# A change to a kernel

A Trainium2 kernel in Tile for eight cores. Each change is traced through the code before it is run; then its result is given, and at the end why.

## The inputs

From the reference program:

~~~python
kernel_name = 'mk_xattn_seq_d2_seqx_r4_41b850'
~~~

The reference program's inputs, by name, type and shape, before any split over the cores:

~~~text
x: bfloat16 [8, 512, 256]
ctx_1024: bfloat16 [8, 1024, 256]
L0_xattn_W_qkv: bfloat16 [768, 256]
L0_xattn_b_qkv: bfloat16 [768]
L0_xattn_W_o: bfloat16 [256, 256]
L0_xattn_b_o: bfloat16 [256]
L0_xattn_ln_gamma: bfloat16 [256]
L0_xattn_ln_beta: bfloat16 [256]
L1_xattn_Wq: bfloat16 [256, 256]
L1_xattn_bq: bfloat16 [256]
L1_xattn_Wk: bfloat16 [256, 256]
L1_xattn_bk: bfloat16 [256]
L1_xattn_Wv: bfloat16 [256, 256]
L1_xattn_bv: bfloat16 [256]
L1_xattn_Wo: bfloat16 [256, 256]
L1_xattn_bo: bfloat16 [256]
L1_xattn_ln_gamma: bfloat16 [256]
L1_xattn_ln_beta: bfloat16 [256]
~~~

## The kernel

This version passes the check below. Lines that stand in the diff are not repeated here, as marked.

~~~python
import concourse.bass as bass
# ... lines 2 to 336 stand in the diff
~~~

## The check

Each version is built for the chip and then run in the instruction-level simulator with its race detector on. The run must end, and the outputs must be finite and agree with the reference within bounds. A version can fail by a data race, a semaphore race, a deadlock, NaN or inf, wrong values, a read of memory that it has not written, or a refusal by the build. The simulator fills memory that was never written with NaN and refuses most reads of bytes that still belong to an earlier tile. Tile gives a tile its slot at its first write; tiles of one tag take their slots in the order in which the code first writes them, while other ready work may be reordered; a deadlock over slots is found when the kernel is built.

## Change 1, to the kernel above

~~~diff
--- before.py
+++ after.py
@@ -2,335 +2,406 @@
 from concourse import mybir
 BF = mybir.dt.bfloat16
 F32 = mybir.dt.float32
+I32 = mybir.dt.int32
 ALU = mybir.AluOpType
 ACTF = mybir.ActivationFunctionType
 AX = mybir.AxisListType
+ET = mybir.EngineType
 ALL8 = ("core_a", "core_b", "hbm")
 GROUPS = [list(range(8))]
+TWO_ONES = 1.003662109375
 def input_shard_spec():
     return {"x": (ALL8, None, None), "ctx_1024": (ALL8, None, None)}
 def kernel(tc, ins, outs):
+    from contextlib import ExitStack
+    import struct
     nc = tc.nc
     P = 128
-    NQT, NKT = 4, 8
-    QB = 256
-    from contextlib import ExitStack
+    NQT, NKT, QB = 4, 8, 256
+    two_ones = struct.unpack("<f", struct.pack("<I", 0x3F803F80))[0]
+    V, A, G, T, S = nc.vector, nc.scalar, nc.gpsimd, nc.tensor, nc.sync
     with ExitStack() as es:
         const = es.enter_context(tc.tile_pool(name="const", bufs=1))
         work = es.enter_context(tc.tile_pool(name="work", bufs=2))
         pp = es.enter_context(tc.tile_pool(name="pp", bufs=6))
         psS = es.enter_context(tc.tile_pool(name="psS", bufs=2, space=bass.MemoryType.PSUM))
-        psA = es.enter_context(tc.tile_pool(name="psA", bufs=2, space=bass.MemoryType.PSUM))
         psM = es.enter_context(tc.tile_pool(name="psM", bufs=2, space=bass.MemoryType.PSUM))
-        V, A, G, T, S = nc.vector, nc.scalar, nc.gpsimd, nc.tensor, nc.sync
+        es.enter_context(tc.manual_schedule(engines={ET.PE, ET.Activation, ET.DVE, ET.SP}))
+        ct = lambda shape, dt, name: const.tile(shape, dt, name=name)
+        wt = lambda shape, dt, name: work.tile(shape, dt, name=name, tag=name)
+        wqkv = [ct([P, 2, 256], BF, f"wqkv{i}") for i in range(3)]
+        wsrc = ins["L0_xattn_W_qkv"][:, :].rearrange("(t p) c -> p t c", p=P)
+        ctx = [ct([P, 4, 256], BF, f"ctx{i}") for i in range(2)]
+        csrc = ins["ctx_1024"][0, :, :].rearrange("(p t) c -> p t c", p=P)
+        xs = [ct([P, 2, 256], BF, f"xs{i}") for i in range(2)]
+        xsrc = ins["x"][0, :, :].rearrange("(p t) c -> p t c", p=P)
+        S.dma_start(out=ctx[0][:], in_=csrc[:, 0:4, :])
+        A.dma_start(out=wqkv[1][:], in_=wsrc[:, 2:4, :])
+        S.dma_start(out=xs[0][:], in_=xsrc[:, 0:2, :])
+        A.dma_start(out=wqkv[0][:], in_=wsrc[:, 0:2, :])
+        S.dma_start(out=ctx[1][:], in_=csrc[:, 4:8, :])
+        A.dma_start(out=wqkv[2][:], in_=wsrc[:, 4:6, :])
         A.preload_act_table_set("natural_log_exp_and_others")
-        wqkv = const.tile([P, 6, 256], BF, name="wqkv")
-        wsrc = ins["L0_xattn_W_qkv"][:, :].rearrange("(t p) c -> p t c", p=P)
-        ctx = const.tile([P, NKT, 256], BF, name="ctx")
-        csrc = ins["ctx_1024"][0, :, :].rearrange("(p t) c -> p t c", p=P)
-        xs = const.tile([P, NQT, 256], BF, name="xs")
-        xsrc = ins["x"][0, :, :].rearrange("(p t) c -> p t c", p=P)
-        S.dma_start(out=ctx[:, 0:4, :], in_=csrc[:, 0:4, :])
-        A.dma_start(out=wqkv[:, 2:4, :], in_=wsrc[:, 2:4, :])
-        S.dma_start(out=ctx[:, 4:8, :], in_=csrc[:, 4:8, :])
-        A.dma_start(out=wqkv[:, 0:2, :], in_=wsrc[:, 0:2, :])
-        S.dma_start(out=xs[:, :, :], in_=xsrc)
-        A.dma_start(out=wqkv[:, 4:6, :], in_=wsrc[:, 4:6, :])
-        ident = const.tile([P, P], BF, name="ident")
+        ident = ct([P, P], BF, "ident")
         G.memset(ident[:], 1.0)
         G.affine_select(out=ident[:], in_=ident[:], compare_op=ALU.is_equal, fill=0.0, base=0,
                         pattern=[[-1, P]], channel_multiplier=1)
-        brow = const.tile([32, P], BF, name="brow")
-        G.memset(brow[:], 0.0)
-        padv = lambda r: brow[r:r + 4, :].rearrange("g (j e) -> g j e", e=32)[:, :, 0:16]
-        hsrc = lambda ap: ap.rearrange("(g j d) -> g j d", j=4, d=16)
+        u32 = lambda ap: ap.bitcast(F32)
+        brow = ct([32, P], BF, "brow")
+        G.memset(u32(brow[:]), 0.0)
         bqkv = ins["L0_xattn_b_qkv"]
-        S.dma_start(out=padv(0), in_=hsrc(bqkv[0:256]))
-        S.dma_start(out=padv(4), in_=hsrc(bqkv[256:512]))
-        A.dma_start(out=padv(8), in_=hsrc(ins["L1_xattn_bq"][:]))
-        A.dma_start(out=padv(12), in_=hsrc(ins["L1_xattn_bk"][:]))
         csplit = lambda ap: ap.rearrange("(c p) -> c p", p=P)
-        S.dma_start(out=brow[16:18, :], in_=csplit(ins["L1_xattn_ln_gamma"][:]))
-        S.dma_start(out=brow[18:20, :], in_=csplit(ins["L1_xattn_ln_beta"][:]))
-        A.dma_start(out=brow[20:22, :], in_=csplit(bqkv[512:768]))
-        A.dma_start(out=brow[22:24, :], in_=csplit(ins["L1_xattn_bv"][:]))
-        wo0 = const.tile([P, 2, 256], BF, name="wo0")
-        S.dma_start(out=wo0[:], in_=ins["L0_xattn_W_o"][:, :].rearrange("(t p) c -> p t c", p=P))
-        w1 = {}
-        for n, eng in (("Wk", S), ("Wv", A), ("Wq", S), ("Wo", A)):
-            w1[n] = const.tile([P, 2, 256], BF, name="w1" + n)
-            eng.dma_start(out=w1[n][:], in_=ins["L1_xattn_" + n][:, :].rearrange("(t p) c -> p t c", p=P))
+        def padded_bias(row, src):
+            d = brow[row:row + 4, :]
+            s = src.rearrange("(a j e d) -> a e j d", a=2, j=4, e=2)
+            for a in range(2):
+                for e in range(2):
+                    r = row + 2 * a + e
+                    G.dma_start(out=brow[r:r + 1, :].rearrange("o (j e d) -> o j e d", e=2, d=16)[:, :, e, :], in_=s[a:a + 1, e, :, :])
+        padded_bias(0, bqkv[0:256])
+        G.dma_start(out=brow[8:10, :], in_=csplit(bqkv[256:512]))
+        wqT = [ct([P, 2, 2, 2, 4, 2, 16], BF, f"wqT{l}") for l in range(2)]
+        G.memset(u32(wqT[0][:].rearrange("p c a e j f d -> p (c a e j f d)")), 0.0)
+        vaug = [[ct([P, 16, 32], BF, f"vaug{l}_{k}") for k in range(NKT)] for l in range(2)]
+        for k in range(NKT):
+            G.memset(u32(vaug[0][k][:])[:, :, 8:16], two_ones)
+        padded_bias(4, ins["L1_xattn_bq"][:])
+        G.dma_start(out=brow[10:12, :], in_=csplit(ins["L1_xattn_bk"][:]))
+        G.dma_start(out=brow[16:18, :], in_=csplit(ins["L1_xattn_ln_gamma"][:]))
+        G.dma_start(out=brow[18:20, :], in_=csplit(ins["L1_xattn_ln_beta"][:]))
+        G.dma_start(out=brow[20:22, :], in_=csplit(bqkv[512:768]))
+        G.dma_start(out=brow[22:24, :], in_=csplit(ins["L1_xattn_bv"][:]))
+        S.dma_start(out=xs[1][:], in_=xsrc[:, 2:4, :])
+        wo = [ct([P, 2, 256], BF, f"wo{l}") for l in range(2)]
+        S.dma_start(out=wo[0][:], in_=ins["L0_xattn_W_o"][:, :].rearrange("(t p) c -> p t c", p=P))
+        w1 = {"Wo": wo[1]}
+        for n in ("Wk", "Wv", "Wq"):
+            w1[n] = ct([P, 2, 256], BF, "w1" + n)
+        for n in ("Wk", "Wv", "Wq", "Wo"):
+            S.dma_start(out=w1[n][:], in_=ins["L1_xattn_" + n][:, :].rearrange("(t p) c -> p t c", p=P))
         bc = {}
-        for n, key, eng in (("g0", "L0_xattn_ln_gamma", S), ("b0", "L0_xattn_ln_beta", A),
-                            ("bo0", "L0_xattn_b_o", S), ("bo1", "L1_xattn_bo", A)):
-            bc[n] = const.tile([P, 256], BF, name="bc_" + n)
-            eng.dma_start(out=bc[n][:], in_=ins[key][:].partition_broadcast(P))
-        eps = const.tile([P, 1], F32, name="eps")
-        V.memset(eps[:], 1e-5)
-        ones = const.tile([P, P], F32, name="ones")
+        for n, key in (("bo0", "L0_xattn_b_o"), ("g0", "L0_xattn_ln_gamma"), ("b0", "L0_xattn_ln_beta"), ("bo1", "L1_xattn_bo")):
+            bc[n] = ct([P, 256], BF, "bc_" + n)
+            S.dma_start(out=bc[n][:], in_=ins[key][:].partition_broadcast(P))
+        ones = ct([P, P], F32, "ones")
         G.memset(ones[:], 1.0)
-        def padded(name):
-            t = const.tile([P, 2, 4, 4, 32], BF, name=name)
-            G.memset(t[:], 0.0)
-            return t
-        wkT0, wqT0 = padded("wkT0"), padded("wqT0")
-        vaug = [const.tile([P, NKT, 16, 32], BF, name=f"vaug{l}") for l in range(2)]
+        G.memset(u32(wqT[1][:].rearrange("p c a e j f d -> p (c a e j f d)")), 0.0)
+        wop = [ct([P, 2, 4, 4, 32], BF, f"wop{l}") for l in range(2)]
         for l in range(2):
-            G.memset(vaug[l][:], 0.0)
-            G.memset(vaug[l][:, :, :, 16:17], 1.0)
-        wkT1, wqT1 = padded("wkT1"), padded("wqT1")
-        biasT = const.tile([P, 32], F32, name="biasT")
-        bps = psM.tile([P, 32], BF, name="bps", tag="m")
-        T.transpose(bps[:], brow[:], ident[0:32, 0:32])
-        V.tensor_copy(biasT[:], bps[:])
-        evac_i = [0]
-        def copy(out, in_, eng=None):
-            (eng or V).tensor_copy(out, in_) if eng is not A else A.copy(out, in_)
-        def transpose_in(src, ntile, name, engs):
-            dst = const.tile([P, 2, ntile * P], BF, name=name)
-            k = 0
-            for h0 in range(0, ntile, 4):
-                for c in range(2):
-                    ps = psS.tile([P, 4 * P], BF, name="tp", tag="s")
-                    for i in range(4):
-                        T.transpose(ps[:, i * P:(i + 1) * P], src[:, h0 + i, c * P:(c + 1) * P], ident[:])
-                    copy(dst[:, c, h0 * P:(h0 + 4) * P], ps[:], engs[k % len(engs)])
-                    k += 1
-            return dst
-        def wT_padded(src, off, dst, eng):
-            for c in range(2):
-                ps = psM.tile([P, 256], BF, name="wtp", tag="m")
+            G.memset(u32(wop[l][:].rearrange("p o g j e -> p (o g j e)")), 0.0)
+        for k in range(NKT):
+            G.memset(u32(vaug[1][k][:])[:, :, 8:16], two_ones)
+        biasT = ct([P, 32], F32, "biasT")
+        def copy(out, in_, eng):
+            A.copy(out, in_) if eng is A else eng.tensor_copy(out, in_)
+        ctxT = [ct([P, 2, 512], BF, f"ctxT{i}") for i in range(2)]
+        xT = [ct([P, 2, QB], BF, f"xT{i}") for i in range(2)]
+        kT = [[ct([P, 1024], BF, f"kT{l}_{a}") for a in range(2)] for l in range(2)]
+        qT = [[[ct([P, QB], BF, f"qT{l}_{b}_{g}") for g in range(4)] for b in range(2)] for l in range(2)]
+        def mtile(n, dt):
+            return psM.tile([P, n], dt, name="mt", tag="m")
+        def stile(n, dt):
+            return psS.tile([P, n], dt, name="st_", tag="s")
+        def t_ctx(i, c, eng, alloc=mtile):
+            ps = alloc(512, BF)
+            for k in range(4):
+                T.transpose(ps[:, k * P:(k + 1) * P], ctx[i][:, k, c * P:(c + 1) * P], ident[:])
+            copy(ctxT[i][:, c, :], ps[:], eng)
+        def t_x(i, eng, alloc=mtile):
+            ps = alloc(512, BF)
+            for c in range(2):
+                for k in range(2):
+                    T.transpose(ps[:, (2 * c + k) * P:(2 * c + k + 1) * P], xs[i][:, k, c * P:(c + 1) * P], ident[:])
+            copy(xT[i][:].rearrange("p c q -> p (c q)"), ps[:], eng)
+        def t_w(src, dst, eng, alloc=mtile):
+            ps = alloc(512, BF)
+            for c in range(2):
                 for o in range(2):
-                    T.transpose(ps[:, o * P:(o + 1) * P], src[:, off + o, c * P:(c + 1) * P], ident[:])
-                copy(dst[:, c, :, :, 0:16], ps[:].rearrange("p (g j d) -> p g j d", j=4, d=16), eng)
-        def wT_plain(src, off, name, eng):
-            dst = const.tile([P, 2, 256], BF, name=name)
-            for c in range(2):
-                ps = psM.tile([P, 256], BF, name="wtp", tag="m")
+                    T.transpose(ps[:, (2 * c + o) * P:(2 * c + o + 1) * P], src[:, o, c * P:(c + 1) * P], ident[:])
+            copy(dst[:].rearrange("p c o -> p (c o)"), ps[:], eng)
+        def t_wq(src, dst, engs, alloc=mtile):
+            ps = alloc(512, BF)
+            for c in range(2):
                 for o in range(2):
-                    T.transpose(ps[:, o * P:(o + 1) * P], src[:, off + o, c * P:(c + 1) * P], ident[:])
-                copy(dst[:, c, :], ps[:], eng)
-            return dst
-        def wo_padded(src, name):
-            tmp = const.tile([P, 2, 4, 4, 32], BF, name=name + "p")
-            G.memset(tmp[:], 0.0)
-            for o in range(2):
-                G.tensor_copy(tmp[:, o, :, :, 0:16], src[:, o, :].rearrange("p (g j d) -> p g j d", j=4, d=16))
-            dst = const.tile([P, 4, 256], BF, name=name)
-            for g in range(4):
-                ps = psM.tile([P, 256], BF, name="wtp", tag="m")
-                for o in range(2):
-                    T.transpose(ps[:, o * P:(o + 1) * P], tmp[:, o, g, :, :].rearrange("p j e -> p (j e)"), ident[:])
-                V.tensor_copy(dst[:, g, :], ps[:])
-            return dst
-        def proj_k(l, g, wT, kT, scale, bcol, engs):
-            for h in range(2):
-                ps = psM.tile([P, 512], F32, name="kps", tag="m")
-                for c in range(2):
-                    T.matmul(ps[:], wT[:, c, g, :, :].rearrange("p j e -> p (j e)"), ctxT[:, c, h * 512:(h + 1) * 512],
-                             start=(c == 0), stop=(c == 1))
-                bias_evac(kT[:, h * 512:(h + 1) * 512], ps[:], scale, bcol, engs[h % len(engs)])
-        def bias_evac(out, ps, scale, bcol, eng):
-            b = biasT[:, bcol:bcol + 1]
+                    T.transpose(ps[:, (2 * c + o) * P:(2 * c + o + 1) * P], src[:, o, c * P:(c + 1) * P], ident[:])
+            v = ps[:].rearrange("p (n j e d) -> p n j e d", n=4, j=4, e=2)
+            for e in range(2):
+                d = dst[:].rearrange("p c a e j f d -> p (c a) e j f d")
+                copy(d[:, :, e, :, e, :], v[:, :, :, e, :], engs[e])
+        def evac(out, ps, scale, b, eng):
             if eng is A:
-                if scale is None:
-                    A.activation(out, ps, ACTF.Identity, bias=b)
-                else:
-                    A.activation(out, ps, ACTF.Identity, bias=b, scale=scale)
+                A.activation(out, ps, ACTF.Identity, bias=b, scale=(1.0 if scale is None else scale))
             elif scale is None:
                 V.tensor_scalar(out, ps, b, None, ALU.add)
             else:
                 V.tensor_scalar(out, ps, scale, b, ALU.mult, ALU.add)
-        def proj_q(g, wT, srcT, n, dst, scale, bcol, eng):
-            ps = psM.tile([P, n], F32, name="qps", tag="m")
-            for c in range(2):
-                T.matmul(ps[:], wT[:, c, g, :, :].rearrange("p j e -> p (j e)"), srcT[:, c, :n], start=(c == 0), stop=(c == 1))
-            bias_evac(dst, ps[:], scale, bcol, eng)
-        def proj_v(l, kt, wT, scale, eng):
-            ps = psM.tile([P, 256], F32, name="vps", tag="m")
-            for c in range(2):
-                T.matmul(ps[:], ctxT[:, c, kt * P:(kt + 1) * P], wT[:, c, :], start=(c == 0), stop=(c == 1))
-            o = vaug[l][:, kt, :, 0:16]
-            i = ps[:].rearrange("p (h d) -> p h d", d=16)
+        def proj_k(l, a, h, w, scale, bcol, eng, alloc=mtile):
+            ps = alloc(512, F32)
+            for c in range(2):
+                T.matmul(ps[:], w[:, c, a * P:(a + 1) * P], ctxT[h][:, c, :], start=(c == 0), stop=(c == 1))
+            evac(kT[l][a][:, h * 512:(h + 1) * 512], ps[:], scale, biasT[:, bcol + a:bcol + a + 1], eng)
+        def proj_q(l, b, g, srcT, scale, bcol, eng, alloc=mtile):
+            ps = alloc(QB, F32)
+            for c in range(2):
+                T.matmul(ps[:], wqT[l][:, c, g // 2, g % 2].rearrange("p j f d -> p (j f d)"), srcT[:, c, :],
+                         start=(c == 0), stop=(c == 1))
+            evac(qT[l][b][g][:], ps[:], scale, biasT[:, bcol + g:bcol + g + 1], eng)
+        def proj_v(l, kt, w, scale, eng, alloc=mtile):
+            ps = alloc(256, F32)
+            i = kt // 4
+            for c in range(2):
+                T.matmul(ps[:], ctxT[i][:, c, (kt % 4) * P:(kt % 4 + 1) * P], w[:, c, :], start=(c == 0), stop=(c == 1))
+            o = vaug[l][kt][:, :, 0:16]
+            v = ps[:].rearrange("p (h d) -> p h d", d=16)
             if scale is None:
-                copy(o, i, eng)
+                copy(o, v, eng)
             else:
-                V.tensor_scalar(o, i, scale, None, ALU.mult)
-        kT = [[const.tile([P, 1024], BF, name=f"kT{l}_{g}") for g in range(4)] for l in range(2)]
-        qT = [[const.tile([P, 512], BF, name=f"qT{l}_{g}") for g in range(4)] for l in range(2)]
-        ctxT = transpose_in(ctx, NKT, "ctxT", [V, A])
-        wT_padded(wqkv, 2, wkT0, V)
-        wT_padded(wqkv, 0, wqT0, A)
-        xT = transpose_in(xs, NQT, "xT", [V, A])
-        for g in range(4):
-            proj_k(0, g, wkT0, kT[0][g], None, 4 + g, [V, A] if g == 0 else [V])
-            proj_q(g, wqT0, xT, 512, qT[0][g][:], None, g, A if g == 0 else V)
-            if g == 0:
-                wvT0 = wT_plain(wqkv, 4, "wvT0", V)
-                for kt in range(NKT):
-                    proj_v(0, kt, wvT0, None, V)
-        onT = {}
-        def attention(l, blk, q0, qn):
-            steps = [(g, kp, hp) for g in range(4) for kp in range(4) for hp in range(2)]
-            S_t, P_t, acc = {}, {}, {}
-            o = work.tile([P, 4, qn], BF, name="onT", tag="onT")
-            def scores(i):
-                g, kp, hp = steps[i]
-                st = psS.tile([P, 2, 2, qn], F32, name="st", tag="s")
-                S_t[i] = st
-                for kk in range(2):
+                V.tensor_scalar(o, v, scale, None, ALU.mult)
+        units = [(l, b, g, kp, j) for l in range(2) for b in range(2) for g in range(4) for kp in range(4) for j in range(4)]
+        sizes = [3] * 84 + [2, 2]
+        steps, p0 = [], 0
+        for n in sizes:
+            steps.append(list(range(p0, p0 + n)))
+            p0 += n
+        S_t, P_t, acc, onT = {}, {}, {}, {}
+        where = {}
+        def scores(s):
+            st = psS.tile([P, 3, 2, QB], F32, name="st", tag="s")
+            S_t[s] = st
+            for kk in range(2):
+                for i, u in enumerate(steps[s]):
+                    l, b, g, kp, j = units[u]
                     kt = kp * 2 + kk
-                    for jj in range(2):
-                        j = hp * 2 + jj
-                        T.matmul(st[:, jj, kk, :], kT[l][g][32 * j:32 * j + 32, kt * P:(kt + 1) * P],
-                                 qT[l][g][32 * j:32 * j + 32, q0:q0 + qn], start=True, stop=True)
-            def pv(i):
-                g, kp, hp = steps[i]
-                if kp == 0 and hp == 0:
-                    acc[g] = psA.tile([P, qn], F32, name="acc", tag="acc")
-                for kk in range(2):
+                    T.matmul(st[:, i, kk, :], kT[l][g // 2][32 * j:32 * j + 32, kt * P:(kt + 1) * P],
+                             qT[l][b][g][32 * j:32 * j + 32, :], start=True, stop=True)
+        def expo(s):
+            n = len(steps[s])
+            pt = pp.tile([P, 3, 2, QB], BF, name="pt", tag="pt")
+            A.activation(pt[:, 0:n], S_t[s][:, 0:n], ACTF.Exp, scale=0.25)
+            for i, u in enumerate(steps[s]):
+                where[u] = (pt, i)
+        def norm(l, b, g):
+            a = acc[(l, b, g)]
+            t1 = wt([P, QB // 32, 32], F32, "t1")
+            V.transpose(t1[:].rearrange("p b e -> p (b e)"), a[:])
+            rec = wt([P, QB // 32, 1], F32, "rec")
+            V.reciprocal(rec[:], t1[:, :, 16:17])
+            t2 = wt([P, QB // 32, 32], BF, "t2")
+            V.tensor_tensor(t2[:], t1[:], rec[:].to_broadcast([P, QB // 32, 32]), ALU.mult)
+            V.transpose(onT[(l, b)][:, g, :], t2[:].rearrange("p b e -> p (b e)"))
+        def pv(us):
+            fin = []
+            for u in us:
+                l, b, g, kp, j = units[u]
+                if kp == 0 and j == 0:
+                    if g == 0:
+                        onT[(l, b)] = ct([P, 4, QB], BF, f"onT{l}_{b}")
+                    acc[(l, b, g)] = mtile(QB, F32)
+                if kp == 3 and j == 3:
+                    fin.append((l, b, g))
+            for kk in range(2):
+                for u in us:
+                    l, b, g, kp, j = units[u]
+                    pt, i = where[u]
                     kt = kp * 2 + kk
-                    for jj in range(2):
-                        j = hp * 2 + jj
-                        T.matmul(acc[g][32 * j:32 * j + 32, :], vaug[l][:, kt, 4 * g + j, :], P_t[i][:, jj, kk, :],
-                                 start=(kt == 0), stop=(kt == NKT - 1))
-                if kp == 3 and hp == 1:
-                    norm(g)
-            def norm(g):
-                t1 = work.tile([P, qn // 32, 32], F32, name="t1", tag="t1")
-                V.transpose(t1[:].rearrange("p b e -> p (b e)"), acc[g][:])
-                rec = work.tile([P, qn // 32, 1], F32, name="rec", tag="rec")
-                V.reciprocal(rec[:], t1[:, :, 16:17])
-                t2 = work.tile([P, qn // 32, 32], BF, name="t2", tag="t2")
-                V.tensor_tensor(t2[:], t1[:], rec[:].to_broadcast([P, qn // 32, 32]), ALU.mult)
-                V.transpose(o[:, g, :], t2[:].rearrange("p b e -> p (b e)"))
-            scores(0)
-            for i in range(len(steps)):
-                if i + 1 < len(steps):
-                    scores(i + 1)
-                P_t[i] = pp.tile([P, 2, 2, qn], BF, name="pt", tag="pt")
-                A.activation(P_t[i][:], S_t[i][:], ACTF.Exp, scale=0.25)
-                pv(i)
-            return o
-        def out_proj(o, woT, t):
-            ps = psM.tile([P, 256], F32, name="yps", tag="m")
+                    h = (g // 2) * 8 + 2 * j + g % 2
+                    T.matmul(acc[(l, b, g)][32 * j:32 * j + 32, :], vaug[l][kt][:, h, :], pt[:, i, kk, :],
+                             start=(kt == 0), stop=(kt == NKT - 1))
+            for f in fin:
+                norm(*f)
+        def out_proj(o, w, t):
+            ps = mtile(256, F32)
             for g in range(4):
-                T.matmul(ps[:], o[:, g, t * P:(t + 1) * P], woT[:, g, :], start=(g == 0), stop=(g == 3))
+                T.matmul(ps[:], o[:, g, t * P:(t + 1) * P], w[:, g, :], start=(g == 0), stop=(g == 3))
             return ps
-        def bo_fold(woT_plain, bvcol, bcast, scale, name):
-            lhs = const.tile([P, 2, P], BF, name=name + "l")
-            for c in range(2):
-                V.tensor_copy(lhs[:, c, :], biasT[:, bvcol + c:bvcol + c + 1].to_broadcast([P, P]))
-            ps = psM.tile([P, 256], F32, name="bops", tag="m")
-            for c in range(2):
-                T.matmul(ps[:], lhs[:, c, :], woT_plain[:, c, :], start=(c == 0), stop=(c == 1))
-            t = const.tile([P, 256], F32, name=name)
+        woT = [ct([P, 4, 256], BF, f"woT{l}") for l in range(2)]
+        woTp = [ct([P, 2, 256], BF, f"woTp{l}") for l in range(2)]
+        bof = [ct([P, 256], F32, f"bof{l}") for l in range(2)]
+        def wo_pad(l, src):
+            for o in range(2):
+                for a in range(2):
+                    G.tensor_copy(wop[l][:, o, 2 * a:2 * a + 2, :, 0:16].rearrange("p e j d -> p j e d"),
+                                  src[:, o, a * P:(a + 1) * P].rearrange("p (j e d) -> p j e d", e=2, d=16))
+        def t_wo(l, gs, eng):
+            ps = mtile(512, BF)
+            for k, g in enumerate(gs):
+                for o in range(2):
+                    T.transpose(ps[:, (2 * k + o) * P:(2 * k + o + 1) * P], wop[l][:, o, g].rearrange("p j e -> p (j e)"), ident[:])
+            copy(woT[l][:, gs[0]:gs[0] + 2, :].rearrange("p g o -> p (g o)"), ps[:], eng)
+        bvl = [ct([P, 2, P], BF, f"bvl{l}") for l in range(2)]
+        def bo_fold(l, scale, bcast):
+            ps = mtile(256, F32)
+            for c in range(2):
+                V.tensor_copy(bvl[l][:, c, :], biasT[:, 20 + 2 * l + c:21 + 2 * l + c].to_broadcast([P, P]))
+            for c in range(2):
+                T.matmul(ps[:], bvl[l][:, c, :], woTp[l][:, c, :], start=(c == 0), stop=(c == 1))
             if scale is None:
-                V.tensor_tensor(t[:], ps[:], bcast[:], ALU.add)
+                V.tensor_tensor(bof[l][:], ps[:], bcast[:], ALU.add)
             else:
-                V.scalar_tensor_tensor(t[:], ps[:], scale, bcast[:], ALU.mult, ALU.add)
-            return t
-        def rstd_of(mv, name):
-            lnv = work.tile([P, 2, 1], F32, name=name + "l", tag=name + "l")
-            A.activation(lnv[:], mv[:, :, 1:2], ACTF.Ln, bias=eps[:])
-            r = work.tile([P, 2, 1], F32, name=name, tag=name)
-            A.activation(r[:], lnv[:], ACTF.Exp, scale=-0.5)
-            return r
-        o_blk = attention(0, 0, 0, QB)
-        wo0T = wo_padded(wo0, "wo0T")
-        wo0Tp = wT_plain(wo0, 0, "wo0Tp", V)
-        bo0f = bo_fold(wo0Tp, 20, bc["bo0"], None, "bo0f")
-        xb0 = const.tile([P, NQT, 256], F32, name="xb0")
-        for t in range(NQT):
-            G.tensor_tensor(xb0[:, t, :], xs[:, t, :], bo0f[:], ALU.add)
-        gam, ngam = {}, {}
-        tern = {}
+                V.scalar_tensor_tensor(bof[l][:], ps[:], scale, bcast[:], ALU.mult, ALU.add)
+        xb0 = [ct([P, 256], F32, f"xb0_{t}") for t in range(NQT)]
+        xb1 = [ct([P, 256], F32, f"xb1_{t}") for t in range(NQT)]
+        gam, tern = {}, {}
         def quant(n):
-            part = const.tile([P, 1], F32, name="part" + n)
+            part = ct([P, 1], F32, "part" + n)
             V.tensor_reduce(part[:], w1[n][:].rearrange("p t c -> p (t c)"), AX.X, ALU.add, apply_absolute_value=True)
-            ps = psM.tile([P, 1], F32, name="gps", tag="m")
+            ps = mtile(1, F32)
             T.matmul(ps[:], ones[:], part[:], start=True, stop=True)
-            gm = const.tile([P, 1], F32, name="gam" + n)
+            gm = ct([P, 1], F32, "gam" + n)
             V.tensor_scalar(gm[:], ps[:], 1.0 / 65536, None, ALU.mult)
-            thr = const.tile([P, 2], F32, name="thr" + n)
+            thr = ct([P, 2], F32, "thr" + n)
             V.tensor_scalar(thr[:, 0:1], gm[:], 1e-5, 0.5, ALU.add, ALU.mult)
             V.tensor_scalar(thr[:, 1:2], gm[:], 1e-5, -0.5, ALU.add, ALU.mult)
-            lt = work.tile([P, 2, 256], BF, name="lt", tag="lt")
+            lt = wt([P, 2, 256], BF, "lt")
             V.tensor_scalar(lt[:], w1[n][:], thr[:, 1:2], None, ALU.is_lt)
-            tr = const.tile([P, 2, 256], BF, name="tern" + n)
-            V.scalar_tensor_tensor(tr[:].rearrange("p t c -> p (t c)"), w1[n][:].rearrange("p t c -> p (t c)"), thr[:, 0:1],
-                                   lt[:].rearrange("p t c -> p (t c)"), ALU.is_gt, ALU.subtract)
+            tr = ct([P, 2, 256], BF, "tern" + n)
+            fl = lambda t: t[:].rearrange("p t c -> p (t c)")
+            V.scalar_tensor_tensor(fl(tr), fl(w1[n]), thr[:, 0:1], fl(lt), ALU.is_gt, ALU.subtract)
             gam[n], tern[n] = gm, tr
-        for n in ("Wk", "Wv", "Wq", "Wo"):
-            quant(n)
-        wT_padded(tern["Wk"], 0, wkT1, V)
-        wvT1 = wT_plain(tern["Wv"], 0, "wvT1", V)
-        wT_padded(tern["Wq"], 0, wqT1, V)
-        for g in range(4):
-            proj_k(1, g, wkT1, kT[1][g], gam["Wk"][:], 12 + g, [V])
-        for kt in range(NKT):
-            proj_v(1, kt, wvT1, gam["Wv"][:], V)
-        wo1T = wo_padded(tern["Wo"], "wo1T")
-        wo1Tp = wT_plain(tern["Wo"], 0, "wo1Tp", V)
-        bo1f = bo_fold(wo1Tp, 22, bc["bo1"], gam["Wo"][:], "bo1f")
-        x1b = const.tile([P, NQT, 256], F32, name="x1b")
-        def mid(blk, o):
-            zs, mv = [], work.tile([P, 2, 2], F32, name="mv", tag="mv")
+        def rstd(var, name):
+            v = wt([P, 2, 1], F32, name + "v")
+            V.tensor_scalar(v[:], var, 1e-5, None, ALU.add)
+            y = wt([P, 2, 1], F32, name + "y")
+            V.tensor_scalar(y[:].bitcast(I32), v[:].bitcast(I32), -0.5, float(0x5F3759DF), ALU.mult, ALU.add)
+            for _ in range(3):
+                a = wt([P, 2, 1], F32, name + "a")
+                V.tensor_tensor(a[:], y[:], y[:], ALU.mult)
+                V.tensor_tensor(a[:], a[:], v[:], ALU.mult)
+                V.tensor_scalar(a[:], a[:], -0.5, 1.5, ALU.mult, ALU.add)
+                y2 = wt([P, 2, 1], F32, name + "z")
+                V.tensor_tensor(y2[:], y[:], a[:], ALU.mult)
+                y = y2
+            return y
+        mid = {}
+        def mid0(b):
+            o, mv, zs = onT[(0, b)], wt([P, 2, 2], F32, "mv"), []
             for tt in range(2):
-                t = blk * 2 + tt
-                ps = out_proj(o, wo0T, tt)
-                z = work.tile([P, 256], F32, name=f"z{tt}", tag=f"z{tt}")
-                V.tensor_tensor(z[:], ps[:], xb0[:, t, :], ALU.add)
-                st = work.tile([P, 6], F32, name="st6", tag="st6")
+                ps = out_proj(o, woT[0], tt)
+                z = wt([P, 256], F32, f"z{tt}")
+                V.tensor_tensor(z[:], ps[:], xb0[2 * b + tt][:], ALU.add)
+                st = wt([P, 6], F32, "st6")
                 V.bn_stats(st[:], z[:])
                 V.bn_aggr(mv[:, tt, :], st[:])
                 zs.append(z)
-            r0 = rstd_of(mv, "r0")
-            mv1 = work.tile([P, 2, 2], F32, name="mv1", tag="mv1")
-            x1s = []
+            r0 = rstd(mv[:, :, 1:2], "r0")
+            mid[b] = (zs, mv, r0)
+        def mid1(b):
+            zs, mv, r0 = mid[b]
+            mv1, x1s = wt([P, 2, 2], F32, "mv1"), []
             for tt in range(2):
-                t = blk * 2 + tt
-                x1 = work.tile([P, 256], F32, name=f"x1{tt}", tag=f"x1{tt}")
+                x1 = wt([P, 256], F32, f"x1{tt}")
                 V.tensor_scalar(x1[:], zs[tt][:], mv[:, tt, 0:1], r0[:, tt, :], ALU.subtract, ALU.mult)
                 V.tensor_tensor(x1[:], x1[:], bc["g0"][:], ALU.mult)
                 V.tensor_tensor(x1[:], x1[:], bc["b0"][:], ALU.add)
-                G.tensor_tensor(x1b[:, t, :], x1[:], bo1f[:], ALU.add)
-                st = work.tile([P, 6], F32, name="st7", tag="st7")
+                st = wt([P, 6], F32, "st7")
                 V.bn_stats(st[:], x1[:])
                 V.bn_aggr(mv1[:, tt, :], st[:])
                 x1s.append(x1)
-            r1 = rstd_of(mv1, "r1")
-            xnT = work.tile([P, 2, QB], BF, name="xnT", tag="xnT")
+            r1 = rstd(mv1[:, :, 1:2], "r1")
             xns = []
             for tt in range(2):
-                xn = work.tile([P, 256], BF, name=f"xn{tt}", tag=f"xn{tt}")
+                xn = wt([P, 256], BF, f"xn{tt}")
                 V.tensor_scalar(xn[:], x1s[tt][:], mv1[:, tt, 0:1], r1[:, tt, :], ALU.subtract, ALU.mult)
                 xns.append(xn)
-            for c in range(2):
-                ps = psM.tile([P, QB], BF, name="xtp", tag="m")
+                G.tensor_tensor(xb1[2 * b + tt][:], x1s[tt][:], bof[1][:], ALU.add)
+            mid[b] = xns
+        def mid2(b):
+            xns = mid[b]
+            xnT = wt([P, 2, QB], BF, "xnT")
+            for c in range(2):
+                ps = mtile(QB, BF)
                 for tt in range(2):
                     T.transpose(ps[:, tt * P:(tt + 1) * P], xns[tt][:, c * P:(c + 1) * P], ident[:])
                 V.tensor_scalar(xnT[:, c, :], ps[:], biasT[:, 16 + c:17 + c], biasT[:, 18 + c:19 + c], ALU.mult, ALU.add)
-            for g in range(4):
-                proj_q(g, wqT1, xnT, QB, qT[1][g][:, blk * QB:(blk + 1) * QB], gam["Wq"][:], 8 + g, V)
-        mid(0, o_blk)
-        o_blk = attention(0, 1, QB, QB)
-        mid(1, o_blk)
+            mid[b] = xnT
         outv = outs[0][:, :, :].rearrange("r (p t) c -> p r t c", p=P)
-        def finish(blk, o):
-            y = const.tile([P, 512], BF, name=f"y{blk}")
+        def finish(b):
+            y = ct([P, 512], BF, f"y{b}")
             for tt in range(2):
-                ps = out_proj(o, wo1T, tt)
-                V.scalar_tensor_tensor(y[:, tt * 256:(tt + 1) * 256], ps[:], gam["Wo"][:], x1b[:, blk * 2 + tt, :], ALU.mult, ALU.add)
-            every = const.tile([P, 8, 512], BF, name=f"every{blk}")
+                ps = out_proj(onT[(1, b)], woT[1], tt)
+                V.scalar_tensor_tensor(y[:, tt * 256:(tt + 1) * 256], ps[:], gam["Wo"][:], xb1[2 * b + tt][:], ALU.mult, ALU.add)
+            every = ct([P, 8, 512], BF, f"every{b}")
             with tc.collective(replica_groups=GROUPS, shared_outs=[every[:]], sems=1) as cc:
                 (recv,) = cc.sems
                 cc.remote_dma_broadcast_einops(every[:], y[:], remote_sem=recv, repeat="R p f -> S p R f")
                 cc.wait_inc(recv, 16, acquire=[every[:]])
             for r0 in range(0, 8, 4):
-                (S if r0 else A).dma_start(out=outv[:, r0:r0 + 4, blk * 2:blk * 2 + 2, :],
+                S.dma_start(out=outv[:, r0:r0 + 4, b * 2:b * 2 + 2, :],
                             in_=every[:, r0:r0 + 4, :].rearrange("p r (t c) -> p r t c", c=256))
-        o_blk = attention(1, 0, 0, QB)
-        finish(0, o_blk)
-        o_blk = attention(1, 1, QB, QB)
-        finish(1, o_blk)
+        wkT = [ct([P, 2, 256], BF, f"wkT{l}") for l in range(2)]
+        wvT = [ct([P, 2, 256], BF, f"wvT{l}") for l in range(2)]
+        t_ctx(0, 0, V, stile)
+        t_ctx(0, 1, A, stile)
+        t_w(wqkv[1], wkT[0], V)
+        t_x(0, A)
+        bps = mtile(32, BF)
+        T.transpose(bps[:], brow[:], ident[0:32, 0:32])
+        V.tensor_copy(biasT[:], bps[:])
+        t_wq(wqkv[0], wqT[0], [V, A])
+        proj_k(0, 0, 0, wkT[0], None, 8, V, stile)
+        proj_q(0, 0, 0, xT[0], None, 0, A, stile)
+        scores(0)
+        t_ctx(1, 0, V)
+        t_ctx(1, 1, A)
+        t_w(wqkv[2], wvT[0], V)
+        scores(1)
+        proj_k(0, 0, 1, wkT[0], None, 8, A)
+        bg = {}
+        def at(m, *fs):
+            bg.setdefault(m, []).extend(fs)
+        F = lambda f, *a: (lambda: f(*a))
+        vf = lambda l, kt, w, sc: F(proj_v, l, kt, w, sc, V)
+        at(0, *[vf(0, kt, wvT[0], None) for kt in range(4)], F(proj_q, 0, 0, 1, xT[0], None, 0, V))
+        at(1, *[vf(0, kt, wvT[0], None) for kt in range(4, 8)])
+        at(2, F(proj_q, 0, 0, 2, xT[0], None, 0, V), F(proj_k, 0, 1, 0, wkT[0], None, 8, V))
+        at(3, F(proj_k, 0, 1, 1, wkT[0], None, 8, V), F(proj_q, 0, 0, 3, xT[0], None, 0, V))
+        at(4, F(t_x, 1, V), F(t_w, wo[0], woTp[0], V))
+        at(5, F(proj_q, 0, 1, 0, xT[1], None, 0, V), F(proj_q, 0, 1, 1, xT[1], None, 0, V), F(wo_pad, 0, wo[0]))
+        at(6, F(proj_q, 0, 1, 2, xT[1], None, 0, V), F(proj_q, 0, 1, 3, xT[1], None, 0, V))
+        at(7, F(t_wo, 0, [0, 1], V), F(t_wo, 0, [2, 3], V))
+        def xb():
+            bo_fold(0, None, bc["bo0"])
+            for t in range(NQT):
+                G.tensor_tensor(xb0[t][:], xs[t // 2][:, t % 2, :], bof[0][:], ALU.add)
+        at(8, xb, F(quant, "Wk"))
+        at(9, lambda: t_w(tern["Wk"], wkT[1], V), F(quant, "Wv"))
+        at(10, lambda: t_w(tern["Wv"], wvT[1], V))
+        at(11, F(quant, "Wq"))
+        at(12, F(mid0, 0))
+        at(13, lambda: t_wq(tern["Wq"], wqT[1], [V, V]), F(quant, "Wo"), lambda: wo_pad(1, tern["Wo"]))
+        def bo1():
+            t_w(tern["Wo"], woTp[1], V)
+            bo_fold(1, gam["Wo"][:], bc["bo1"])
+        k1 = lambda a, h: (lambda: proj_k(1, a, h, wkT[1], gam["Wk"][:], 10, V))
+        v1 = lambda kt: (lambda: proj_v(1, kt, wvT[1], gam["Wv"][:], V))
+        q1 = lambda b, g: (lambda: proj_q(1, b, g, mid[b], gam["Wq"][:], 4, V))
+        at(14, bo1, F(mid1, 0))
+        at(15, k1(0, 0), k1(0, 1))
+        at(16, F(mid2, 0), v1(0))
+        at(17, q1(0, 0), v1(1), v1(2))
+        at(18, v1(3), v1(4), v1(5))
+        at(19, v1(6), v1(7), q1(0, 1))
+        at(20, k1(1, 0), k1(1, 1))
+        at(21, q1(0, 2), q1(0, 3))
+        at(23, F(mid0, 1))
+        at(24, F(mid1, 1), F(t_wo, 1, [0, 1], V), F(t_wo, 1, [2, 3], V))
+        at(26, F(mid2, 1))
+        at(27, q1(1, 0), q1(1, 1))
+        at(28, q1(1, 2), q1(1, 3))
+        at(34, F(finish, 0))
+        ns = len(steps)
+        for m in range(0, ns // 2):
+            expo(2 * m)
+            if 2 * m + 2 < ns:
+                scores(2 * m + 2)
+            fs = bg.get(m, [])
+            h = (len(fs) + 1) // 2
+            for f in fs[:h]:
+                f()
+            expo(2 * m + 1)
+            if 2 * m + 3 < ns:
+                scores(2 * m + 3)
+            pv(steps[2 * m] + steps[2 * m + 1])
+            for f in fs[h:]:
+                f()
+        finish(1)
~~~

### Trace

Step 1. Hunks in order.
- Header: adds `I32`, `ET`, an unused `TWO_ONES`, and local `two_ones` from bits 0x3F803F80.
- Pools: `psA` goes. `psS` and `psM` stay at two slots. `tc.manual_schedule` covers PE, Activation, DVE and SP.
- Loads: `wqkv`, `ctx` and `xs` are split into separate tiles. Bias rows of `brow` are renumbered and loaded from GpSimd.
- `vaug` becomes one tile per key tile. The memset now covers only `[:, :, 8:16]` of the 4-byte view.
- `kT` becomes two unpadded tiles per layer. `wqT` is padded by parity and `qT` is one tile per block and group.
- Attention becomes a stream of 256 units in 86 steps, with tag "s" tiles of [P,3,2,256] F32. `acc` moves into tag "m".
- `rstd` uses an integer guess and Newton steps. The `mid` work splits into three parts.
- A background table `bg` and a main loop run half of each list before `pv` and half after it.

Step 2. Does PSUM fit? A tag "s" tile holds 3 × 2 × 256 × 4 = 6144 bytes, three banks, and two slots take six. Tag "m" is at most 512 F32, one bank, and two slots take two. The sum is eight banks, the whole of PSUM per the Trainium skill's PSUM page.

Step 3. Do scores from different row tiles meet in one bank? `st[:, i, kk, :]` gives each `i` 2 × 256 × 4 = 2048 bytes, exactly one bank. Three consecutive units have three different `j`, and both `kk` of a unit use the same `j`. Within one `st` tile, one bank sees one row tile. The second `start=True` clears bits, not data, so the first half of the bank survives.

Step 4. Can slots of tag "m" lock up? `acc` holds one slot through a group, and each background tile is read before the next is written. At a group edge, such as units 12 to 17 at m=2, `acc` of group 0 and of group 1 are both live, but no third tile is first written inside `pv`; `norm` then reads group 0 out. Slots come from a free pool, so code order makes progress.

Step 5. Are heads matched? `kT[l][g // 2][32 * j:...]` covers heads 8a+2j and 8a+2j+1. `copy(d[:, :, e, :, e, :], ...)` fills only parity e, and the memset zeroes the rest, so the contraction selects head 8a+2j+e. `h = (g // 2) * 8 + 2 * j + g % 2` is the same head, and `padded_bias` writes row 2a+e, which is g. `wo_pad` places head 8a+2j+e at group 2a+e, position j. The indices agree.

Step 6. Who writes `vaug[0][k]`? The view `u32(vaug[0][k][:])` is [P,16,16], so `[:, :, 8:16]` covers bf16 columns 16 to 31 of every head. Columns 0 to 15 are written only by `o = vaug[l][kt][:, :, 0:16]` in `proj_v`. The old `G.memset(vaug[l][:], 0.0)` over the full tile is gone. Every `pv` must therefore follow the `proj_v` of its `kt`.

Step 7. Trip m=0. The list is `at(0, *[vf(0, kt, wvT[0], None) for kt in range(4)], F(proj_q, 0, 0, 1, ...))`: five entries. `h = (len(fs) + 1) // 2` gives 3. `for f in fs[:h]` runs `proj_v` for kt = 0, 1 and 2. Then come `expo(1)`, `scores(3)` and `pv(steps[0] + steps[1])`. Only afterwards does `fs[h:]` run `proj_v` for kt = 3, and `proj_q`.

Step 8. Which `kt` does that `pv` read? `steps[0]` is units 0, 1, 2 and `steps[1]` is 3, 4, 5. Units 0 to 3 have kp=0. Units 4 and 5 have kp=1, with j=0 and j=1. With `kt = kp * 2 + kk`, units 4 and 5 read kt=2 at kk=0 and kt=3 at kk=1. The matmul takes `vaug[l][kt][:, h, :]`, all 32 columns of heads 0 and 2 in `vaug[0][3]`.

Is there any earlier writer of columns 0 to 15 of `vaug[0][3]`? The setup before the loop calls `t_ctx`, `t_w`, `t_x`, `t_wq`, `proj_k`, `proj_q` and `scores`, and never `proj_v`. No writer precedes the read.

Could scheduling move the write forward? PE is under `manual_schedule`, and in code order the read precedes the write, so the dependency is a write after a read. That fixes the wrong order. The memory is from a `bufs=1` pool with its own name, so it holds the simulator's NaN fill. The accumulator rows for j=0 and j=1 of group 0 would take it.

Step 9. Do other trips repeat this? At m=1 four entries give h=2, so kt 4 and 5 are written before `pv` of units 6 to 11, which read kt 2 to 5; kt 3 is by then written. At m=2 units 12 to 15 read kt 6 and 7, written at the end of m=1. Layer 1 first reads `vaug[1]` at m=21 for unit 128, after the last `v1` at m=19. The fault stands only at kt=3 in m=0.

Step 10. Remaining places.
- `scores(10)` at m=4 needs q group 2 and `kT[0][1]`, done by m=3. `scores(42)` at m=20 needs `q1(0, 0)` at m=17 and `k1(0, 0)` at m=15.
- `mid0(0)` at m=12 follows unit 63, in step 21, finished at m=10. `finish(0)` at m=34 follows unit 191, in step 63, finished at m=31.
- `rstd`: the Vector ALU is fp32, so the integer guess loses low bits only, and three Newton rounds restore the accuracy.
- `t_wq` has V and A reading one bank, but Tile serialises two engines on one bank.

Step 11. Weighing. The read of `vaug[0][3]` columns 0 to 15 ahead of its only writer is fixed by code order on every schedule and comes in the first loop trip. NaN in layer 0's output is its consequence, ranked second as a label. No certain build refusal was found. The forecast is a read of memory that was never written.

Verdict before the run: it reads memory that it has not written, or goes out of bounds (chance of passing: 4 in 100).

### Result

The version read memory that it had not written, or went out of bounds.

~~~text
concourse.bass_interp.WorkerFailure: Worker process crashed during simulation: 1 (exit code 1), 2 (exit code 1), 3 (exit code 1), 4 (exit code 1), 5 (exit code 1), 6 (exit code 1), 7 (exit code 1), 8 (exit code 1)
Worker 1 raised RuntimeError: Attempt to read data for sbuf tensor vaug0_3_141 (id: 20) accessed memory that's partially uninitialized
(The other workers' errors are in this exception's `raised`, and on stderr.)
~~~

## Trying a fix

Steps 7 and 8 already found this. The message's `vaug0_3_141` is `vaug[0][3]`: with five entries in `at(0, ...)`, `h` is 3, so `proj_v` for kt = 3 stands behind the `pv` whose units 4 and 5 read it at kk=1.

~~~diff
--- before.py
+++ after.py
@@ -352,5 +352,5 @@
         F = lambda f, *a: (lambda: f(*a))
         vf = lambda l, kt, w, sc: F(proj_v, l, kt, w, sc, V)
-        at(0, *[vf(0, kt, wvT[0], None) for kt in range(4)], F(proj_q, 0, 0, 1, xT[0], None, 0, V))
+        at(0, lambda: [proj_v(0, kt, wvT[0], None, V) for kt in range(4)], F(proj_q, 0, 0, 1, xT[0], None, 0, V))
         at(1, *[vf(0, kt, wvT[0], None) for kt in range(4, 8)])
         at(2, F(proj_q, 0, 0, 2, xT[0], None, 0, V), F(proj_k, 0, 1, 0, wkT[0], None, 8, V))
~~~

The list for m=0 now has two entries, so `h` is 1 and all four `proj_v` calls precede `pv`. `proj_q` for group 1 stays behind `pv`, yet ahead of `scores(5)` at m=1, its first reader. No tile is added, and no `acc` is live while the four tag "m" tiles pass through. At m=1, kt 4 and 5 are written in time. The remaining risk is a later fault that the early stop hid, in `rstd` or the collective. Chance of passing: 84 in 100.

The patched version passed the check.

The run confirms that with all four `proj_v` calls ahead of `pv` the read of unwritten columns is gone, and that neither `rstd` nor the collective hid a second fault; the patched version was not run on a chip. The patch cures the fault. It gives up only the place of kt = 3 behind `pv` in trip 0. The printed lists show no other place to mend.

## Why change 1 failed

The deciding rule is the check's: most reads of memory that was never written are refused, and this matmul's read of `vaug[0][3]` is one of them. The GpSimd memset through `[:, :, 8:16]` covers only columns 16 to 31 of each head, so columns 0 to 15 depend on `proj_v` alone.

Before the change, `G.memset(vaug[l][:], 0.0)` covered the full tile, and the loop over `NKT` ran every layer-0 `proj_v` before `attention`.

A chip would be harmed too (not run): by the code's order the matmul would use leftover SBUF bytes as values of V.

The trace in hindsight. Steps 6 to 8 decided it, and they hold. Recounting step 9 agrees: units 6 to 11 read kt 2 to 5, and unit 128 lies in step 42, at m=21. The failing version was built and reached the simulator, which already settles the PSUM fit of step 2 and the slot doubt of step 4, since a deadlock over slots is found at the build. Its run stops too early to test the rest. The patched version, which leaves those lines alone, settles in the simulator the head matching of step 5 and the `rstd` accuracy of step 10.

To carry over. When a full-tile memset is narrowed and the remaining columns are filled by background work split around a consumer, compute the split point of each trip and check that each tile index the consumer reads has its writer ahead of it: in the setup, in an earlier trip, or in the part of the same trip's list that runs before the consumer.
